# A change to a kernel

A Trainium2 kernel in raw Bass. Each change is traced through the code before it is run; then its result is given, and at the end why.

## The inputs

From the reference program:

~~~python
kernel_name = 'mk_conv_seq_d2_conv_nchw192_r2_618e9b'
~~~

The reference program's inputs, by name, type and shape:

~~~text
x: float32 [4, 96, 32, 32]
L0_conv_gamma: float32 [96]
L0_conv_beta: float32 [96]
L0_conv_W_in: float32 [96, 384]
L0_conv_conv_w: float32 [192, 4]
L0_conv_conv_b: float32 [192]
L0_conv_W_xproj: float32 [192, 38]
L0_conv_W_dt: float32 [6, 192]
L0_conv_b_dt: float32 [192]
L0_conv_A_log: float32 [192, 16]
L0_conv_D: float32 [192]
L0_conv_W_out: float32 [192, 96]
L1_conv_bn_gamma: float32 [96]
L1_conv_bn_beta: float32 [96]
L1_conv_qkv_w: float32 [288, 96]
L1_conv_qkv_b: float32 [288]
L1_conv_dm_w: float32 [49, 32, 7, 7]
L1_conv_dm_b: float32 [49]
L1_conv_rel_bias: float32 [49, 6]
L1_conv_proj_w: float32 [96, 96]
L1_conv_proj_b: float32 [96]
L1_conv_c1_w: float32 [384, 96]
L1_conv_c1_b: float32 [384]
L1_conv_c2_w: float32 [96, 384]
L1_conv_c2_b: float32 [96]
~~~

## The kernel

This version passes the check below. Parts that the changes do not touch are left out, as marked.

~~~python
from contextlib import ExitStack
import concourse.bass as bass
from concourse import mybir
import numpy as np
F32 = mybir.dt.float32
BF16 = mybir.dt.bfloat16
ALU = mybir.AluOpType
ACT = mybir.ActivationFunctionType
AX = mybir.AxisListType
B, C, H, W = 4, 96, 32, 32
L = H * W
HALF = L // 2
E_IN, N_ST, RANK, TAPS = 192, 16, 6, 4
PAD = TAPS - 1
E_LO, E_HI = 128, E_IN - 128
PAIR_ROWS = E_HI
LN_EPS = 1e-5
A_RING, H_RING, HC_RING, C_RING, SUM_LAG = 3, 3, 4, 4, 3
ROWS = 3 * 2 * N_ST + RANK
LOADS = [4, 7, 12, 8]
HEADS, HD, WIN = 6, 16, 7
K2 = WIN * WIN
R = WIN // 2
HP = H + 2 * R
V_ROW = HD * HP
IMAGES = B * HEADS
PAIRS = IMAGES // 2
TILES = IMAGES // 4
X4_ROWS = H + 4
X4_RING = 6
G_BANKS = 4
BN_EPS = 1e-5
BN_VAR, BN_DONE = 2 * B + 1, 2 * B + 7
L1_LOADS = [7, 12]
DVE_ROWS = (5, 5, 5, 5, 5, 4)
DVE_MLP = {(4, 4): ((0, 0),), (5, 0): ((0, 8),), (5, 1): ((1, 0),), (5, 2): ((1, 8), (2, 0)), (5, 3): ((2, 8),)}
LAST_TILE = [(HEADS * b + HEADS - 1) // 4 for b in range(B)]
def scan_order(ap, direction):
    return ap if direction == 0 else ap[:, ::-1]
def cols(th, n=HALF):
    return slice(th * n, (th + 1) * n)
TILE_ORDER = [("L", 0, 0), ("L", 1, 0), ("H", 0, 0), ("L", 0, 1), ("L", 1, 1), ("H", 0, 1),
              ("L", 2, 0), ("H", 1, 0), ("L", 3, 0), ("L", 2, 1), ("H", 1, 1), ("L", 3, 1)]
N_TILES = len(TILE_ORDER)
UNITS = N_TILES * N_ST
XR_SLOT = (0, 1, 2, 3, 4, 5, 3, 6, 0, 4, 1, 5)
XR_TILES = 7
STEPS = {"conv": TAPS, "xp": 2}
FIRST = [("cen", 0), ("var", 0), ("cen", 1), ("var", 1), ("conv", 0), ("conv", 2), ("xp", 0, 0), ("dt", 0),
         ("conv", 1)]
PLAN = [
# ... lines 52 to 68 left out
LAST = [("out", 5, 3, 0), ("out", 5, 3, 1)]
JOBS = [f + (th,) for f in FIRST for th in range(2)] + [p[1:] for p in PLAN] + LAST
DONE_AT = {p[1:]: p[0] + STEPS.get(p[1], 1) for p in PLAN}
CONVS = [j[1] for j in JOBS if j[0] == "conv" and j[2] == 0]
SEQS = [j[1:3] for j in JOBS if j[0] == "xp" and j[3] == 0]
SKIP_AT = (42, 60, 75, 142, 158, 171)
def group_tiles(g):
    return 6 * (g // 3) + g % 3, 6 * (g // 3) + g % 3 + 3
def tile_rows(t, b):
    return slice(0, E_LO) if TILE_ORDER[t][0] == "L" else slice(E_HI * (b % 2), E_HI * (b % 2) + E_HI)
def seq_slot(b, d):
    return 2 * (b % 2) + d
def tile_seqs(t):
    kind, i, d = TILE_ORDER[t]
    return [(i, d)] if kind == "L" else [(2 * i, d), (2 * i + 1, d)]
def tile_of(kind, i, d):
    return TILE_ORDER.index((kind, i, d))
def mamba(nc, t, x1, c_d):
    with ExitStack() as ctx:
        def sb(name, shape, dt=F32):
            return ctx.enter_context(nc.sbuf_tensor(name, shape, dt))
        def ps(name, shape):
            return ctx.enter_context(nc.psum_tensor(name, shape, F32))
        def sem(name):
            return ctx.enter_context(nc.semaphore(name))
# ... lines 94 to 130 left out
        left_dve = sem("left_dve")
# ... lines 132 to 142 left out
        soft = sem("soft")
# ... lines 144 to 156 left out
        def J(*job):
            return JOBS.index(job) + 1
        def bank(*job):
            return f_ps[:, J(*job) % 2, :]
        def left(eng, n):
            same = [j for j in JOBS[:n] if (j[0] == "out") == (JOBS[n - 1][0] == "out")]
            eng.wait_ge(left_dve if JOBS[n - 1][0] == "out" else left_act, len(same))
        def xr_of(t):
            return xr[:, XR_SLOT[t], :]
        def kind_of(t):
            return 0 if TILE_ORDER[t][0] == "L" else 1
        @block.sync
        def _(sp):
            def both(column, name):
                return [(column[:, 0:1], t[name][0:E_LO]), (column[0:E_HI, 1:2], t[name][E_LO:E_IN]),
                        (column[E_HI:128, 1:2], t[name][E_LO:E_IN])]
            groups = [
                [(x1[:, 0, :], t["x"][0]), (center[:, :, :], t["center"]), (norm[:, 0:1], t["gamma"]),
                 (norm[:, 1:2], t["beta"])],
                [(x1[:, 1, :], t["x"][1]),
                 (conv_w_rows.rearrange("p j e -> p (j e)"), t["conv_w"].to_broadcast([C, TAPS * E_IN])),
                 (w_in, t["W_in"][:, 0:E_IN]), (w_z[:, :], t["W_in"][:, E_IN:])] + both(conv_b, "conv_b"),
                [(w_x[:, 0, :], t["W_xproj"][0:E_LO]), (w_x[0:E_HI, 1, :], t["W_xproj"][E_LO:E_IN]),
                 (w_x[E_HI:128, 1, :], t["W_xproj"][E_LO:E_IN]), (w_dt[ROWS - RANK:ROWS, :], t["W_dt"]),
                 (pick_f, t["pick"]), (ident[:, :], t["ident"]), (a_neg[:, 0, :], t["A_log"][0:E_LO]),
                 (a_neg[0:E_HI, 1, :], t["A_log"][E_LO:E_IN]), (a_neg[E_HI:128, 1, :], t["A_log"][E_LO:E_IN])] +
                both(b_dt, "b_dt"),
                [(w_out[:, 0, :], t["W_out"][0:E_LO]), (w_out[0:E_HI, 1, :], t["W_out"][E_LO:E_IN]),
                 (w_out[E_HI:128, 1, :], t["W_out"][E_LO:E_IN])] + both(d_skip, "D") +
                [(x1[:, b, :], t["x"][b]) for b in (2, 3)],
            ]
            assert [len(g) for g in groups] == LOADS
            for group, done in zip(groups, loaded):
                for dst, src in group:
                    sp.dma_start(dst, src).then_inc(done, 16)
            for k in range(UNITS):
                tile, n = divmod(k, N_ST)
                if n == 0:
                    for b, d in tile_seqs(tile):
                        sp.wait_ge(c_stored[seq_slot(b, d)], 16 * (b // 2 + 1))
                if k >= C_RING:
                    sp.wait_ge(hc_done, k - C_RING + 1)
                kind, i, d = TILE_ORDER[tile]
                if kind == "L":
                    sp.dma_start(c_rep[:, k % C_RING, :], c_d[2 * i + d, n:n + 1, :].to_broadcast([128, L]))\
                        .then_inc(c_in[k % C_RING], 16)
                else:
                    for part in range(2):
                        sp.dma_start(c_rep[E_HI * part:E_HI * part + E_HI, k % C_RING, :],
                                     c_d[2 * (2 * i + part) + d, n:n + 1, :].to_broadcast([E_HI, L]))\
                            .then_inc(c_in[k % C_RING], 16)
        def c_loads(k):
            return sum(len(tile_seqs(i // N_ST)) for i in range(k % C_RING, k + 1, C_RING))
        @block.tensor
        def _(pe):
            def free(n):
                if n > 2:
                    left(pe, n - 2)
            def norm_job(name, b, th):
                n = J(name, b, th)
                free(n)
                if name == "cen":
                    pe.matmul(bank(name, b, th)[0:C, :], center[:, 0, :], x1[:, b, cols(th)], start=True,
                              stop=True).then_inc(job_done, 1)
                else:
                    pe.wait_ge(squared, 2 * b + th + 1)
                    pe.matmul(bank(name, b, th)[0:C, :], center[:, 1, :], var[:, cols(th)], start=True,
                              stop=True).then_inc(job_done, 1)
            def conv_job(tile, th, j):
# ... lines 226 to 228 left out
                if j == 0:
                    free(J("conv", tile, th))
                    pe.wait_ge(normalised, (i if kind == "L" else 2 * i + 1) + 1)
                if kind == "L":
                    mm = pe.matmul(out, w_taps[:, j, 0:E_LO], xn[:, i, s:s + HALF], start=(j == 0),
# ... lines 234 to 238 left out
                if j == TAPS - 1:
                    mm.then_inc(job_done, 1)
            def xp_job(b, d, th, part):
                out = bank("xp", b, d, th)[0:ROWS, :]
# ... lines 243 to 252 left out
            def dt_job(tile, th):
                n = J("dt", tile, th)
                free(n)
                rank = slice(ROWS - RANK, ROWS)
                for b, d in tile_seqs(tile):
                    left(pe, J("xp", b, d, 1))
                    w = w_dt[rank, 0:E_LO] if kind_of(tile) == 0 else w_dt[rank, E_LO:E_IN]
                    mm = pe.matmul(bank("dt", tile, th)[tile_rows(tile, b), :], w,
                                   dbc[rank, seq_slot(b, d), cols(th)], start=True, stop=True)
                mm.then_inc(job_done, 1)
            def z_job(g, th):
                n = J("z", g, th)
                free(n)
                tile = group_tiles(g)[0]
                for b, _ in tile_seqs(tile):
                    w = w_z[:, 0:E_LO] if kind_of(tile) == 0 else w_z[:, E_LO:E_IN]
                    mm = pe.matmul(bank("z", g, th)[tile_rows(tile, b), :], w,
                                   xn[:, b, PAD + th * HALF:PAD + th * HALF + HALF], start=True, stop=True)
                mm.then_inc(job_done, 1)
            def out_job(g, b, th):
                n = J("out", g, b, th)
                free(n)
                tile = group_tiles(g)[0]
                rows = tile_rows(tile, b)
                pe.wait_ge(gated, g + 1)
                pe.matmul(bank("out", g, b, th)[0:C, :], w_out[rows, kind_of(tile), :], y[rows, g % 3, cols(th)],
                          start=True, stop=True).then_inc(job_done, 1)
# ... lines 280 to 360 left out
        def _(act):
            def leave(job, out, src, func=ACT.Identity, **kw):
                act.wait_ge(job_done, J(*job))
                nc.scalar.activation(out, src, func, **kw).then_inc(left_act, 1)
            def xi(b, s):
                return xn[:, b, PAD + s.start:PAD + s.stop]
            def center_left(b, th):
                if b >= 1:
                    act.wait_ge(inverse, b)
                leave(("cen", b, th), xi(b, cols(th)), bank("cen", b, th)[0:C, :])
                left(act, J("cen", b, th))
                if b >= 1:
                    act.wait_ge(scaled, b)
                nc.scalar.activation(var[:, cols(th)], xi(b, cols(th)), ACT.Square).then_inc(squared, 1)
            def variance_left(b, th):
                leave(("var", b, th), var[:, cols(th)], bank("var", b, th)[0:C, :], ACT.Ln, bias=norm[:, 2:3])
                if th == 1:
                    left(act, J("var", b, 1))
                    nc.scalar.activation(var[:, :], var[:, :], ACT.Exp, scale=-0.5).then_inc(inverse, 1)
            def affine(b):
                act.wait_ge(scaled, b + 1)
                nc.scalar.activation(xi(b, cols(0, L)), xi(b, cols(0, L)), ACT.Identity, scale=norm[:, 0:1],
                                     bias=norm[:, 1:2]).then_inc(normalised, 1)
# ... lines 384 to 396 left out
            def silu(tile):
                left(act, J("conv", tile, 1))
                nc.scalar.activation(xr_of(tile), xr_of(tile), ACT.Silu).then_inc(xr_ready, 1)
# ... lines 400 to 412 left out
            def middle(b, d):
                slot, i = seq_slot(b, d), SEQS.index((b, d))
                act.wait_ge(st_rest, i + 1)
                if i:
                    act.wait_ge(st_done, i)
                nc.scalar.activation(st[64:96, slot, :], dbc[64:96, slot, :], ACT.Copy).then_inc(st_mid, 1)
                nc.scalar.activation(mid[0:32, :], dbc[0:32, slot, :], ACT.Copy).then_inc(st_mid, 1)
# ... lines 420 to 431 left out
            def softplus(tile):
                left(act, J("dt", tile, 1))
                nc.scalar.activation(t3[:, :], t3[:, :], ACT.Exp, scale=-1.0).then_inc(soft_act, 1)
                act.wait_ge(soft_act, 2 * tile + 1)
                nc.scalar.activation(t4[:, :], t3[:, :], ACT.Ln, bias=1.0).then_inc(soft_act, 1)
            def z_left(g, th):
                if g and th == 0:
                    act.wait_ge(gated, g)
                leave(("z", g, th), z[:, cols(th)], bank("z", g, th))
                if th == 1:
                    left(act, J("z", g, 1))
                    nc.scalar.activation(z[:, :], z[:, :], ACT.Silu).then_inc(z_ready, 1)
# ... lines 444 to 466 left out
            def decay(k):
                if k >= UNITS:
                    return
                tile, n = divmod(k, N_ST)
                if n == 0:
                    act.wait_ge(soft, 5 * tile + 4)
                if k >= A_RING:
                    act.wait_ge(scanned, k - A_RING + 1)
                nc.scalar.activation(a[:, k % A_RING, :], dt[:, tile % 2, :], ACT.Exp,
                                     scale=a_neg[:, kind_of(tile), n:n + 1]).then_inc(exp_done, 1)
            def copy_y(k):
                tile, n = divmod(k - SUM_LAG, N_ST)
                if n == 0 and 0 < tile <= N_TILES and TILE_ORDER[tile - 1][2] == 0:
                    g = 3 * ((tile - 1) // 6) + (tile - 1) % 3
                    act.wait_ge(summed, N_ST * tile)
                    if g >= 3:
                        for b, _ in tile_seqs(group_tiles(g - 3)[0]):
                            act.wait_ge(job_done, J("out", g - 3, b, 1))
                    nc.scalar.activation(y[:, g % 3, :], y_ps[:, :], ACT.Copy).then_inc(y_copied, 1)
            act.wait_ge(loaded[0], 16 * LOADS[0])
            act.wait_ge(set_up, 1)
# ... lines 488 to 520 left out
            for k in range(UNITS):
                copy_y(k)
                decay(k + 2)
                front(k)
        def scale_norm(engine, eng, b):
            eng.wait_ge(inverse, b + 1)
            engine.tensor_tensor(xn[:, b, PAD:PAD + L], xn[:, b, PAD:PAD + L], var[:, :], ALU.mult)\
                .then_inc(scaled, 1)
        def rest(engine, eng, i):
            b, d = SEQS[i]
            slot = seq_slot(b, d)
            eng.wait_ge(st_high, i + 1)
            eng.wait_ge(c_stored[slot], 16 * (b // 2 + 1))
            engine.tensor_tensor(dbc[0:96, slot, :], dbc[0:96, slot, :], st[:, slot, :], ALU.subtract)\
                .then_inc(st_rest, 1)
        def lowest(engine, eng, i):
            slot = seq_slot(*SEQS[i])
            eng.wait_ge(st_mid, 2 * i + 2)
            engine.tensor_tensor(st[0:32, slot, :], dbc[0:32, slot, :], mid[0:32, :], ALU.subtract)\
                .then_inc(st_done, 1)
        def soft_one(engine, eng, tile):
            eng.wait_ge(soft_act, 2 * tile + 2)
            if tile >= 2:
                eng.wait_ge(bu_done, N_ST * (tile - 1))
            engine.tensor_scalar(u[:, tile % 2, :], t3[:, :], 1.0, 1.0, ALU.add, ALU.subtract).then_inc(soft, 1)
        def soft_lost(engine, eng, tile):
            eng.wait_ge(soft, 5 * tile + 1)
            engine.tensor_tensor(t4[:, :], t4[:, :], u[:, tile % 2, :], ALU.subtract).then_inc(soft, 1)
        def soft_more(engine, eng, tile):
            eng.wait_ge(soft, 5 * tile + 2)
            engine.tensor_tensor(t4[:, :], t4[:, :], t3[:, :], ALU.add).then_inc(soft, 1)
        def soft_sum(engine, eng, tile):
            eng.wait_ge(soft, 5 * tile + 3)
            engine.tensor_tensor(dt[:, tile % 2, :], dt[:, tile % 2, :], t4[:, :], ALU.add).then_inc(soft, 1)
        def dt_times_x(engine, eng, tile):
            eng.wait_ge(soft, 5 * tile + 4)
            eng.wait_ge(xr_ready, CONVS.index(tile) + 1)
            engine.tensor_tensor(u[:, tile % 2, :], dt[:, tile % 2, :], xr_of(tile), ALU.mult).then_inc(soft, 1)
        @block.gpsimd
        def _(pool):
            def skip(g):
                f, r = group_tiles(g)
                pool.wait_ge(soft, 5 * (r + 1))
                nc.gpsimd.tensor_tensor(xr_of(f), xr_of(f), xr_of(r), ALU.add).then_inc(skip_sum, 1)
            def front(k):
                for at, name, *job in PLAN:
                    done = DONE_AT[(name, *job)]
                    if name == "xp" and job[2] == 1:
                        if done + 1 == k:
                            rest(nc.gpsimd, pool, SEQS.index(tuple(job[0:2])))
                        if done + 2 == k:
                            lowest(nc.gpsimd, pool, SEQS.index(tuple(job[0:2])))
                    if name == "dt" and job[1] == 1:
                        if done + 1 == k:
                            soft_one(nc.gpsimd, pool, job[0])
                        if done + 2 == k:
                            soft_lost(nc.gpsimd, pool, job[0])
                        if done + 3 == k:
                            soft_more(nc.gpsimd, pool, job[0])
                        if done + 4 == k:
                            soft_sum(nc.gpsimd, pool, job[0])
                        if done + 5 == k:
                            dt_times_x(nc.gpsimd, pool, job[0])
                    if name == "var" and job[1] == 1 and done + 1 == k:
                        scale_norm(nc.gpsimd, pool, job[0])
                if k in SKIP_AT:
                    skip(SKIP_AT.index(k))
            def read_out(k):
                pool.wait_ge(scanned, k + 1)
                pool.wait_ge(c_in[k % C_RING], 16 * c_loads(k))
                if k >= HC_RING:
                    pool.wait_ge(summed, k - HC_RING + 1)
                nc.gpsimd.tensor_tensor(hc[:, k % HC_RING, :], h[:, k % H_RING, :], c_rep[:, k % C_RING, :],
                                        ALU.mult).then_inc(hc_done, 1)
            for k in range(UNITS):
                read_out(k)
                front(k)
        @block.vector
        def _(dve):
            def add_out(g, b, th):
                dve.wait_ge(job_done, J("out", g, b, th))
                nc.vector.scalar_tensor_tensor(out=x1[:, b, cols(th)], in0=bank("out", g, b, th)[0:C, :], scalar=0.5,
                                               in1=x1[:, b, cols(th)], op0=ALU.mult, op1=ALU.add)\
                    .then_inc(left_dve, 1)
            def gate(g):
                f, r = group_tiles(g)
                kind = kind_of(f)
                dve.wait_ge(summed, N_ST * (r + 1))
                dve.wait_ge(skip_sum, g + 1)
                nc.vector.scalar_tensor_tensor(out=y_ps[:, :], in0=xr_of(f), scalar=d_skip[:, kind:kind + 1],
                                               in1=y_ps[:, :], op0=ALU.mult, op1=ALU.add).then_inc(y_skip, 1)
                dve.wait_ge(y_skip, g + 1)
                dve.wait_ge(z_ready, g + 1)
                nc.vector.tensor_tensor(y[:, g % 3, :], y_ps[:, :], z[:, :], ALU.mult).then_inc(gated, 1)
            def times_b(k):
                tile, n = divmod(k, N_ST)
                if n == 0:
                    dve.wait_ge(soft, 5 * (tile + 1))
                dve.wait_ge(spread, k + 1)
                nc.vector.tensor_tensor(bu[:, k % 2, :], bu[:, k % 2, :], u[:, tile % 2, :], ALU.mult)\
                    .then_inc(bu_done, 1)
            def scan(k):
                d = TILE_ORDER[k // N_ST][2]
                dve.wait_ge(exp_done, k + 1)
                dve.wait_ge(bu_done, k + 1)
                if k >= H_RING:
                    dve.wait_ge(hc_done, k - H_RING + 1)
                nc.vector.tensor_tensor_scan(
                    scan_order(h[:, k % H_RING, :], d), scan_order(a[:, k % A_RING, :], d),
                    scan_order(bu[:, k % 2, :], d), 0.0, ALU.mult, ALU.add).then_inc(scanned, 1)
            def front(k):
                for at, name, *job in PLAN:
                    if name == "out" and at == k:
                        add_out(*job)
                tile, n = divmod(k - SUM_LAG + 1, N_ST)
                if n == 0 and 0 < tile <= N_TILES and TILE_ORDER[tile - 1][2] == 1:
                    gate(3 * ((tile - 1) // 6) + (tile - 1) % 3)
# ... lines 638 to 652 left out
            dve.wait_ge(a_exp, 1)
            nc.vector.tensor_scalar(a_neg[:, :, :], a_neg[:, :, :], -1.0, None, ALU.mult).then_inc(set_up, 1)
            rest(nc.vector, dve, 0)
            soft_one(nc.vector, dve, 0)
# ... lines 657 to 670 left out
def attention(nc, t, x1, scratch):
    scores_d, v_d, o_d = scratch
    with ExitStack() as ctx:
        def sb(name, shape, dt=F32):
            return ctx.enter_context(nc.sbuf_tensor(name, shape, dt))
        def ps(name, shape):
            return ctx.enter_context(nc.psum_tensor(name, shape, F32))
        def sem(name):
            return ctx.enter_context(nc.semaphore(name))
# ... lines 680 to 698 left out
        x4 = sb("x4", [128, X4_RING, X4_ROWS, HP])
        sc = sb("sc", [128, 2, L])
        at = sb("at", [128, 2, K2, W])
        mx = sb("mx", [128, W])
        den = sb("den", [128, 2, W])
        vw = sb("vw", [128, 2, WIN, HD, HP])
        prod_v = sb("prod_v", [128, WIN, HD, W])
        prod_p = sb("prod_p", [128, WIN, HD, W])
        acc_v = sb("acc_v", [128, HD, W])
        acc_p = sb("acc_p", [128, HD, W])
        o_t = sb("o_t", [128, HD, W])
        o = sb("o", [C, L])
        up = sb("up", [128, 3, L])
        sc_ps = ps("sc_ps", [128, 2, 2, HALF])
        g_ps = ps("g_ps", [128, G_BANKS, HALF])
        loaded = [sem(f"l1_loaded{i}") for i in range(2)]
        padded = sem("padded")
# ... lines 716 to 718 left out
        job_done = sem("g_done")
        left_act = sem("left_act")
        left_dve = sem("left_dve")
        x4_in = [sem(f"x4_in{i}") for i in range(X4_RING // 2)]
        scored = sem("scored")
        sc_out = sem("sc_out")
# ... lines 725 to 727 left out
        at_in = [sem(f"at_in{i}") for i in range(2)]
        vw_in = [sem(f"vw_in{i}") for i in range(2)]
        soft = sem("soft")
        less = sem("less")
        exped = sem("exped")
        pv = sem("pv")
        pp = sem("pp")
        normed = sem("normed")
        o_stored = sem("o_stored")
        o_in = sem("o_in")
        out_s = sem("out_stored")
        block = ctx.enter_context(nc.Block())
        def pv_before(j):
            return sum(5 * n for n in DVE_ROWS[:j])
        def pp_before(j):
            return sum(5 * (WIN - n) - 1 for n in DVE_ROWS[:j])
        def job_list():
            seq = [("bias", m) for m in range(3)]
            for b in range(B):
                if b == 0:
                    seq += [("qkv", 0, i) for i in range(6)]
                for p in range(3 * b, 3 * b + 3):
                    if p == 3 * b and b + 1 < B:
                        seq += [("qkv", b + 1, i) for i in range(6)]
            seq += [("mlp", b, i) for b in range(B) for i in range(10)]
            return {name: n + 1 for n, name in enumerate(seq)}
        JOB = job_list()
        def by_dve(name):
            return name[0] == "bias" or name[0] == "mlp" and name[2] not in range(2, 8)
        def left(eng, name):
            mine = [n for n in JOB if by_dve(n) == by_dve(name)]
            eng.wait_ge(left_dve if by_dve(name) else left_act, mine.index(name) + 1)
        @block.sync
        def _(sp):
# ... lines 762 to 780 left out
                    .then_inc(sides, 16)
            def put_x4(p):
                b = p // 3
                if p % 3 == 0:
                    left(sp, ("qkv", b, 3))
                if p >= X4_RING // 2:
                    sp.wait_ge(scored, 2 * (p - X4_RING // 2) + 2)
                for i in range(2):
                    hd = 2 * (p % 3) + i
                    for j in range(4):
                        rows = X4_ROWS if j < 3 else H
                        sp.dma_start(x4[32 * j:32 * j + 32, (2 * p + i) % X4_RING, 0:rows, :],
                                     qk[32 * (hd % 4):32 * (hd % 4) + 32, hd // 4, b % 2, j:j + rows, :])\
                            .then_inc(x4_in[p % (X4_RING // 2)], 16)
            def store_v(b):
                left(sp, ("qkv", b, 5))
                for hd in range(HEADS):
                    sp.dma_start(v_d[HEADS * b + hd, R:R + H].rearrange("y c x -> c y x"),
                                 v[HD * hd:HD * hd + HD, b % 2, :, :]).then_inc(v_stored[b], 16)
            def load_tile(j):
                for i in range(2):
                    sp.wait_ge(sc_stored[i], 32 * (j + 1))
                if j >= 2:
                    sp.wait_ge(pv, pv_before(j - 1))
                    sp.wait_ge(pp, pp_before(j - 1))
                for i in range(4):
                    sp.dma_start(at[32 * i:32 * i + 32, j % 2, :, :],
                                 scores_d[4 * j + i].rearrange("k (y x) -> y k x", x=W)).then_inc(at_in[j % 2], 16)
                sp.wait_ge(sides, 32)
                for b in range(4 * j // HEADS, (4 * j + 3) // HEADS + 1):
# ... lines 811 to 816 left out
            def store_o(j):
                sp.wait_ge(normed, j + 1)
                for i in range(4):
                    sp.dma_start(o_d[4 * j + i].rearrange("c (y x) -> y c x", x=W), o_t[32 * i:32 * i + 32, :, :])\
                        .then_inc(o_stored, 16)
            def load_o(b):
                sp.wait_ge(o_stored, 64 * ((HEADS * b + HEADS - 1) // 4 + 1))
                if b:
                    sp.wait_ge(job_done, JOB["mlp", b - 1, 1])
                sp.dma_start(o[:, :], o_d[HEADS * b:HEADS * (b + 1)].rearrange("i c n -> (i c) n")).then_inc(o_in, 16)
# ... lines 827 to 852 left out
        def _(pe):
            def free(job):
                if job > G_BANKS:
                    left(pe, list(JOB)[job - G_BANKS - 1])
            def bank(job):
                return g_ps[:, job % G_BANKS, :]
            def qkv(b, i):
                n = JOB["qkv", b, i]
                free(n)
                m, th = i // 2, i % 2
                w = (slice(0, 128), slice(128, 192), slice(192, 288))[m]
                pe.matmul(bank(n)[0:w.stop - w.start, :], qkv_s[:, w], x1[:, b, cols(th)], start=True,
                          stop=True).then_inc(job_done, 1)
            def score(p):
                pe.wait_ge(x4_in[p % 3], 16 * 8 * (p // 3 + 1))
                for th in range(2):
                    if p >= 2:
                        pe.wait_ge(sc_out, 2 * (p - 2) + th + 1)
                    for dx in range(WIN):
                        for w, rows, y0 in ((w_up, 128, 0), (w_low, 96, 4)):
                            for i in range(2):
                                y = 16 * th + y0
                                mm = pe.matmul(sc_ps[64 * i:64 * i + 64, p % 2, th, :], w[:, dx, :],
                                               x4[0:rows, (2 * p + i) % X4_RING, y:y + 16, dx:dx + W],
                                               start=(dx == 0 and y0 == 0), stop=(dx == WIN - 1 and y0 == 4))
                    mm.then_inc(scored, 1)
            def mlp(b, i):
                n = JOB["mlp", b, i]
                free(n)
                if i < 2:
                    if i == 0:
                        pe.wait_ge(o_in, 16 * (b + 1))
                    pe.matmul(bank(n)[0:C, :], proj_w[:, :], o[:, cols(i)], start=True, stop=True)\
                        .then_inc(job_done, 1)
                elif i < 8:
                    m, th = (i - 2) % 3, (i - 2) // 3
                    left(pe, ("mlp", b, th))
                    pe.matmul(bank(n)[:, :], c1_w[:, 128 * m:128 * m + 128], x1[:, b, cols(th)], start=True,
                              stop=True).then_inc(job_done, 1)
                else:
                    th = i - 8
                    left(pe, ("mlp", b, 4 + 3 * th))
                    for m in range(3):
                        mm = pe.matmul(bank(n)[0:C, :], c2_w[:, m, :], up[:, m, cols(th)], start=(m == 0),
                                       stop=(m == 2))
                    mm.then_inc(job_done, 1)
            pe.wait_ge(loaded[0], 16 * L1_LOADS[0])
            pe.wait_ge(bn_step, BN_DONE)
            for m, w in enumerate((slice(0, 128), slice(128, 192), slice(192, 288))):
                n = JOB["bias", m]
                pe.matmul(bank(n)[0:w.stop - w.start, 0:1], qkv_w[:, w], bn_shift[:, :], start=True,
                          stop=True).then_inc(job_done, 1)
            for i in range(6):
                qkv(0, i)
            pe.wait_ge(loaded[1], 16 * L1_LOADS[1])
            for p in range(PAIRS):
                if p % 3 == 0 and p // 3 + 1 < B:
                    for i in range(6):
                        qkv(p // 3 + 1, i)
                score(p)
            for b in range(B):
                for i in range(10):
                    mlp(b, i)
        @block.scalar
        def _(act):
            def qkv(b, i):
                n = JOB["qkv", b, i]
                m, th = i // 2, i % 2
                act.wait_ge(job_done, n)
                y0 = 16 * th
                rows = (128, 64, C)[m]
                src = g_ps[0:rows, n % G_BANKS, :].rearrange("p (y x) -> p y x", x=W)
                if m < 2:
                    if b >= 2 and i == 0:
                        for s in x4_in:
                            act.wait_ge(s, 16 * 8 * (b - 1))
                    dst = qk[0:rows, m, b % 2, R + y0:R + y0 + 16, R:R + W]
                else:
                    if b >= 2 and th == 0:
                        act.wait_ge(v_stored[b - 2], 16 * HEADS)
                    dst = v[:, b % 2, y0:y0 + 16, R:R + W]
                nc.scalar.activation(dst, src, ACT.Identity, bias=qkv_bias[0:rows, m:m + 1],
                                     scale=qkv_scale[0:rows, m:m + 1]).then_inc(left_act, 1)
            def store_scores(p):
                if p == 0:
                    act.wait_ge(rel_ready, 1)
                for th in range(2):
                    act.wait_ge(scored, 2 * p + th + 1)
                    if p >= 2 and th == 0:
                        act.wait_ge(sc_stored[p % 2], 32 * (p // 2))
                    nc.scalar.activation(sc[:, p % 2, cols(th)], sc_ps[:, p % 2, th, :], ACT.Identity,
                                         bias=rel[:, p % 3:p % 3 + 1]).then_inc(sc_out, 1)
                act.wait_ge(sc_out, 2 * p + 2)
                for i in range(2):
                    act.dma_start(scores_d[2 * p + i], sc[64 * i:64 * i + K2, p % 2, :]).then_inc(sc_stored[p % 2], 16)
            def exps(j):
                act.wait_ge(less, j + 1)
                nc.scalar.activation(at[:, j % 2], at[:, j % 2], ACT.Exp).then_inc(exped, 1)
            def mlp(b):
                for i in range(2, 8):
                    n = JOB["mlp", b, i]
                    m, th = (i - 2) % 3, (i - 2) // 3
                    act.wait_ge(job_done, n)
                    nc.scalar.activation(up[:, m, cols(th)], g_ps[:, n % G_BANKS, :], ACT.Gelu,
                                         bias=c1_b[:, m:m + 1]).then_inc(left_act, 1)
            act.wait_ge(bn_step, BN_VAR)
            nc.scalar.activation(bn_scale[:, :], bn_mv[:, 1:2], ACT.Sqrt, bias=bn[:, 2:3]).then_inc(bn_step, 1)
            act.wait_ge(left_dve, 3)
            act.wait_ge(zeroed, 1)
            for i in range(6):
                qkv(0, i)
            for p in range(PAIRS):
                if p % 3 == 0 and p // 3 + 1 < B:
                    for i in range(6):
                        qkv(p // 3 + 1, i)
                if p % 2 == 0 and p:
                    exps(p // 2 - 1)
                store_scores(p)
            exps(TILES - 1)
            for b in range(B):
                mlp(b)
        def product(engine, j, dy, prod):
            e = at[:, j % 2, WIN * dy:WIN * dy + WIN, :].unsqueeze(2).broadcast_to([128, WIN, HD, W])
            win = vw[:, j % 2, dy]
            shifted = bass.AP(win.tensor, win.offset, [list(win.ap[0]), [1, WIN], [HP, HD], [1, W]])
            return engine.tensor_tensor(prod[:, :, :, :], shifted, e, ALU.mult)
        def fold(engine, eng, s, base, prod, acc, first):
            for n, (lo, hi) in enumerate((((0, 3), (4, 7)), ((0, 2), (2, 4)))):
                eng.wait_ge(s, base + n)
                engine.tensor_tensor(prod[:, lo[0]:lo[1]], prod[:, lo[0]:lo[1]], prod[:, hi[0]:hi[1]],
                                     ALU.add).then_inc(s, 1)
            eng.wait_ge(s, base + 2)
            if first:
                engine.tensor_tensor(acc[:, :, :], prod[:, 0], prod[:, 1], ALU.add).then_inc(s, 1)
                return
            engine.tensor_tensor(prod[:, 0], prod[:, 0], prod[:, 1], ALU.add).then_inc(s, 1)
            eng.wait_ge(s, base + 3)
            engine.tensor_tensor(acc[:, :, :], acc[:, :, :], prod[:, 0], ALU.add).then_inc(s, 1)
        @block.gpsimd
        def _(pool):
            nc.gpsimd.memset(qk[:, :, :, :, :], 0.0)
            nc.gpsimd.memset(v[:, :, :, :], 0.0).then_inc(zeroed, 1)
            nc.gpsimd.memset(zeros[:, :], 0.0).then_inc(zeroed, 1)
            for j in range(TILES):
                pool.wait_ge(soft, 3 * j + 1)
                pool.wait_ge(at_in[j % 2], 64 * (j // 2 + 1))
                nc.gpsimd.tensor_tensor(at[:, j % 2], at[:, j % 2],
                                        mx[:, :].unsqueeze(1).broadcast_to([128, K2, W]),
                                        ALU.subtract).then_inc(less, 1)
                pool.wait_ge(exped, j + 1)
                pool.wait_ge(vw_in[j % 2], 64 * (j // 2 + 1))
                for n, dy in enumerate(range(DVE_ROWS[j], WIN)):
                    base = pp_before(j) + max(5 * n - 1, 0)
                    if n == 0 and j:
                        pool.wait_ge(normed, j)
                    if base:
                        pool.wait_ge(pp, base)
                    product(nc.gpsimd, j, dy, prod_p).then_inc(pp, 1)
                    fold(nc.gpsimd, pool, pp, base + 1, prod_p, acc_p, n == 0)
        @block.vector
        def _(dve):
            nc.vector.memset(w_up[:, :, :], 0.0)
# ... lines 1015 to 1025 left out
            dve.wait_ge(bn_step, BN_VAR + 2)
            nc.vector.tensor_tensor(bn_scale[:, :], bn_scale[:, :], bn[:, 0:1], ALU.mult).then_inc(bn_step, 1)
            dve.wait_ge(bn_step, BN_VAR + 3)
            nc.vector.tensor_tensor(bn_shift[:, :], bn_mv[:, 0:1], bn_scale[:, :], ALU.mult).then_inc(bn_step, 1)
            dve.wait_ge(bn_step, BN_VAR + 4)
            nc.vector.tensor_tensor(bn_shift[:, :], bn[:, 1:2], bn_shift[:, :], ALU.subtract).then_inc(bn_step, 1)
            nc.vector.tensor_scalar(qkv_s[:, :], qkv_w[:, :], bn_scale[:, 0:1], None, ALU.mult).then_inc(bn_step, 1)
            for m, rows in enumerate((128, 64, C)):
                n = JOB["bias", m]
                dve.wait_ge(job_done, n)
                nc.vector.scalar_tensor_tensor(out=qkv_bias[0:rows, m:m + 1], in0=g_ps[0:rows, n % G_BANKS, 0:1],
                                               scalar=qkv_b[0:rows, m:m + 1], in1=qkv_scale[0:rows, m:m + 1],
                                               op0=ALU.add, op1=ALU.mult).then_inc(left_dve, 1)
            dve.wait_ge(loaded[1], 16 * L1_LOADS[1])
            nc.vector.tensor_scalar(rel[:, :], rel[:, :], dm_b[:, 0:1], None, ALU.add).then_inc(rel_ready, 1)
            def mlp_out(b, i):
                n = JOB["mlp", b, i]
                bias = proj_b if i < 2 else c2_b
                dve.wait_ge(job_done, n)
                if i >= 8:
                    left(dve, ("mlp", b, i - 8))
                nc.vector.scalar_tensor_tensor(out=x1[:, b, cols(i % 2)], in0=g_ps[0:C, n % G_BANKS, :],
                                               scalar=bias[:, 0:1], in1=x1[:, b, cols(i % 2)],
                                               op0=ALU.add, op1=ALU.add).then_inc(left_dve, 1)
            def maximum(j):
                dve.wait_ge(at_in[j % 2], 64 * (j // 2 + 1))
                if j:
                    dve.wait_ge(less, j)
                nc.vector.tensor_reduce(mx[:, :], at[:, j % 2].rearrange("p k x -> p x k"), AX.X, ALU.max)\
                    .then_inc(soft, 1)
            def tile(j):
                dve.wait_ge(exped, j + 1)
                nc.vector.tensor_reduce(den[:, 0, :], at[:, j % 2].rearrange("p k x -> p x k"), AX.X, ALU.add)\
                    .then_inc(soft, 1)
                dve.wait_ge(soft, 3 * j + 2)
                nc.vector.reciprocal(den[:, 1, :], den[:, 0, :]).then_inc(soft, 1)
                dve.wait_ge(vw_in[j % 2], 64 * (j // 2 + 1))
                for n, dy in enumerate(range(DVE_ROWS[j])):
                    base = pv_before(j) + max(5 * n - 1, 0)
                    if n == DVE_ROWS[j] - 1 and j + 1 < TILES:
                        maximum(j + 1)
                    for m, i in DVE_MLP.get((j, n), ()):
                        mlp_out(m, i)
                        mlp_out(m, i + 1)
                    if base:
                        dve.wait_ge(pv, base)
                    product(nc.vector, j, dy, prod_v).then_inc(pv, 1)
                    fold(nc.vector, dve, pv, base + 1, prod_v, acc_v, n == 0)
                base = pv_before(j + 1) - 1
                dve.wait_ge(pv, base)
                dve.wait_ge(pp, pp_before(j + 1))
                nc.vector.tensor_tensor(acc_v[:, :, :], acc_v[:, :, :], acc_p[:, :, :], ALU.add).then_inc(pv, 1)
                dve.wait_ge(pv, base + 1)
                dve.wait_ge(soft, 3 * j + 3)
                if j:
                    dve.wait_ge(o_stored, 64 * j)
                nc.vector.tensor_tensor(o_t[:, :, :], acc_v[:, :, :],
                                        den[:, 1, :].unsqueeze(1).broadcast_to([128, HD, W]),
                                        ALU.mult).then_inc(normed, 1)
            maximum(0)
            for j in range(TILES):
                tile(j)
            for i in (0, 1, 8, 9):
                mlp_out(B - 1, i)
def program(nc, t):
    scratch = (nc.dram_tensor("scores_d", (IMAGES, K2, L), F32, kind="Internal").ap(),
               nc.dram_tensor("v_d", (IMAGES, HP, HD, HP), F32, kind="Internal").ap(),
               nc.dram_tensor("o_d", (IMAGES, HD, L), F32, kind="Internal").ap())
    with nc.sbuf_tensor("x1", [C, B, L], F32) as x1:
        mamba(nc, t, x1, nc.dram_tensor("c_d", (2 * B, N_ST, L), F32, kind="Internal").ap())
        attention(nc, t, x1, scratch)
def constants():
    center = np.stack([np.eye(C) - 1.0 / C, np.full((C, C), 1.0 / C)], 1)
    q_scale = np.ones((128, 3))
    q_scale[:, 0:2] = np.tile(np.repeat([HD ** -0.5, 1.0], HD), 4)[:, None]
    return {"center": center, "ident": np.eye(128), "pick": np.tile(np.eye(2 * N_ST, N_ST), (3, 1)),
            "qkv_scale": q_scale}
def kernel(**inputs):
# ... lines 1104 to 1106 left out
    def col(v):
        return v.reshape(-1, 1)
# ... lines 1109 to 1126 left out
    for name, v in arrays.items():
        v = np.ascontiguousarray(v)
        feed[f"in_{name}"] = v
        t[name] = nc.dram_tensor(f"in_{name}", v.shape, F32, kind="ExternalInput").ap()
    t["out"] = nc.dram_tensor("out_x", (B, C, L), F32, kind="ExternalOutput").ap()
# ... lines 1132 to 1135 left out
~~~

## The check

Each version is built for the chip and then run in the instruction-level simulator with its race detector on. The run must end, and the outputs must be finite and agree with the reference within bounds. A version can fail by a data race, a semaphore race, a deadlock, NaN or inf, wrong values, a read of memory that it has not written, or a refusal by the build. The simulator fills memory that was never written with NaN and refuses most reads of bytes that still belong to an earlier tile.

## Change 1, to the kernel above

~~~diff
--- before.py
+++ after.py
@@ -28,12 +28,12 @@
 TILES = IMAGES // 4
 X4_ROWS = H + 4
 X4_RING = 6
-G_BANKS = 4
+G_BANKS = 2
 BN_EPS = 1e-5
 BN_VAR, BN_DONE = 2 * B + 1, 2 * B + 7
 L1_LOADS = [7, 12]
-DVE_ROWS = (5, 5, 5, 5, 5, 4)
-DVE_MLP = {(4, 4): ((0, 0),), (5, 0): ((0, 8),), (5, 1): ((1, 0),), (5, 2): ((1, 8), (2, 0)), (5, 3): ((2, 8),)}
+DVE_ROWS = (4, 4, 4, 4, 4, 4)
+DVE_MLP = {(4, 7): ((0, 0),), (5, 0): ((0, 8),), (5, 1): ((1, 0),), (5, 2): ((1, 8),), (5, 3): ((2, 0),), (5, 7): ((2, 8),)}
 LAST_TILE = [(HEADS * b + HEADS - 1) // 4 for b in range(B)]
 def scan_order(ap, direction):
     return ap if direction == 0 else ap[:, ::-1]
@@ -699,17 +699,19 @@
         x4 = sb("x4", [128, X4_RING, X4_ROWS, HP])
         sc = sb("sc", [128, 2, L])
         at = sb("at", [128, 2, K2, W])
-        mx = sb("mx", [128, W])
         den = sb("den", [128, 2, W])
         vw = sb("vw", [128, 2, WIN, HD, HP])
         prod_v = sb("prod_v", [128, WIN, HD, W])
         prod_p = sb("prod_p", [128, WIN, HD, W])
-        acc_v = sb("acc_v", [128, HD, W])
         acc_p = sb("acc_p", [128, HD, W])
         o_t = sb("o_t", [128, HD, W])
         o = sb("o", [C, L])
         up = sb("up", [128, 3, L])
-        sc_ps = ps("sc_ps", [128, 2, 2, HALF])
+        sc_ps = ps("sc_ps", [128, 2, HALF])
+        e_ps = ps("e_ps", [128, 3 * HALF])
+        acc_ps = ps("acc_ps", [128, HALF])
+        mx = e_ps[:, 3 * HALF - W:]
+        acc_v = acc_ps.rearrange("p (c x) -> p c x", x=W)
         g_ps = ps("g_ps", [128, G_BANKS, HALF])
         loaded = [sem(f"l1_loaded{i}") for i in range(2)]
         padded = sem("padded")
@@ -730,6 +732,7 @@
         soft = sem("soft")
         less = sem("less")
         exped = sem("exped")
+        e_copied = sem("e_copied")
         pv = sem("pv")
         pp = sem("pp")
         normed = sem("normed")
@@ -738,7 +741,11 @@
         out_s = sem("out_stored")
         block = ctx.enter_context(nc.Block())
         def pv_before(j):
-            return sum(5 * n for n in DVE_ROWS[:j])
+            return sum(8 * n for n in DVE_ROWS[:j])
+        def row_start(j, r):
+            return pv_before(j) + max(8 * r - 1, 0)
+        def e_rows(lo, hi):
+            return e_ps[:, WIN * W * lo:WIN * W * hi].rearrange("p (k x) -> p k x", x=W)
         def pp_before(j):
             return sum(5 * (WIN - n) - 1 for n in DVE_ROWS[:j])
         def job_list():
@@ -781,8 +788,8 @@
                     .then_inc(sides, 16)
             def put_x4(p):
                 b = p // 3
-                if p % 3 == 0:
-                    left(sp, ("qkv", b, 3))
+                if p % 3 != 1:
+                    left(sp, ("qkv", b, 1 if p % 3 == 0 else 3))
                 if p >= X4_RING // 2:
                     sp.wait_ge(scored, 2 * (p - X4_RING // 2) + 2)
                 for i in range(2):
@@ -866,13 +873,13 @@
             def score(p):
                 pe.wait_ge(x4_in[p % 3], 16 * 8 * (p // 3 + 1))
                 for th in range(2):
-                    if p >= 2:
-                        pe.wait_ge(sc_out, 2 * (p - 2) + th + 1)
+                    if p >= 1:
+                        pe.wait_ge(sc_out, 2 * (p - 1) + th + 1)
                     for dx in range(WIN):
                         for w, rows, y0 in ((w_up, 128, 0), (w_low, 96, 4)):
                             for i in range(2):
                                 y = 16 * th + y0
-                                mm = pe.matmul(sc_ps[64 * i:64 * i + 64, p % 2, th, :], w[:, dx, :],
+                                mm = pe.matmul(sc_ps[64 * i:64 * i + 64, th, :], w[:, dx, :],
                                                x4[0:rows, (2 * p + i) % X4_RING, y:y + 16, dx:dx + W],
                                                start=(dx == 0 and y0 == 0), stop=(dx == WIN - 1 and y0 == 4))
                     mm.then_inc(scored, 1)
@@ -906,10 +913,10 @@
                 qkv(0, i)
             pe.wait_ge(loaded[1], 16 * L1_LOADS[1])
             for p in range(PAIRS):
+                score(p)
                 if p % 3 == 0 and p // 3 + 1 < B:
                     for i in range(6):
                         qkv(p // 3 + 1, i)
-                score(p)
             for b in range(B):
                 for i in range(10):
                     mlp(b, i)
@@ -940,14 +947,21 @@
                     act.wait_ge(scored, 2 * p + th + 1)
                     if p >= 2 and th == 0:
                         act.wait_ge(sc_stored[p % 2], 32 * (p // 2))
-                    nc.scalar.activation(sc[:, p % 2, cols(th)], sc_ps[:, p % 2, th, :], ACT.Identity,
+                    nc.scalar.activation(sc[:, p % 2, cols(th)], sc_ps[:, th, :], ACT.Identity,
                                          bias=rel[:, p % 3:p % 3 + 1]).then_inc(sc_out, 1)
+                    if p % 2 == 0 and p and th == 0:
+                        exps(p // 2 - 1)
                 act.wait_ge(sc_out, 2 * p + 2)
                 for i in range(2):
                     act.dma_start(scores_d[2 * p + i], sc[64 * i:64 * i + K2, p % 2, :]).then_inc(sc_stored[p % 2], 16)
             def exps(j):
                 act.wait_ge(less, j + 1)
                 nc.scalar.activation(at[:, j % 2], at[:, j % 2], ACT.Exp).then_inc(exped, 1)
+                act.wait_ge(exped, j + 1)
+                if j:
+                    act.wait_ge(pv, row_start(j - 1, DVE_ROWS[j - 1] - 1) + 1)
+                nc.scalar.activation(e_rows(0, DVE_ROWS[j]), at[:, j % 2, 0:WIN * DVE_ROWS[j], :], ACT.Copy)\
+                    .then_inc(e_copied, 1)
             def mlp(b):
                 for i in range(2, 8):
                     n = JOB["mlp", b, i]
@@ -962,43 +976,41 @@
             for i in range(6):
                 qkv(0, i)
             for p in range(PAIRS):
+                store_scores(p)
                 if p % 3 == 0 and p // 3 + 1 < B:
                     for i in range(6):
                         qkv(p // 3 + 1, i)
-                if p % 2 == 0 and p:
-                    exps(p // 2 - 1)
-                store_scores(p)
             exps(TILES - 1)
             for b in range(B):
                 mlp(b)
-        def product(engine, j, dy, prod):
-            e = at[:, j % 2, WIN * dy:WIN * dy + WIN, :].unsqueeze(2).broadcast_to([128, WIN, HD, W])
+        def product(engine, j, dy, e, prod):
             win = vw[:, j % 2, dy]
             shifted = bass.AP(win.tensor, win.offset, [list(win.ap[0]), [1, WIN], [HP, HD], [1, W]])
-            return engine.tensor_tensor(prod[:, :, :, :], shifted, e, ALU.mult)
-        def fold(engine, eng, s, base, prod, acc, first):
+            return engine.tensor_tensor(prod[:, :, :, :], shifted,
+                                        e.unsqueeze(2).broadcast_to([128, WIN, HD, W]), ALU.mult)
+        def fold_p(pool, base, first):
             for n, (lo, hi) in enumerate((((0, 3), (4, 7)), ((0, 2), (2, 4)))):
-                eng.wait_ge(s, base + n)
-                engine.tensor_tensor(prod[:, lo[0]:lo[1]], prod[:, lo[0]:lo[1]], prod[:, hi[0]:hi[1]],
-                                     ALU.add).then_inc(s, 1)
-            eng.wait_ge(s, base + 2)
+                pool.wait_ge(pp, base + n)
+                nc.gpsimd.tensor_tensor(prod_p[:, lo[0]:lo[1]], prod_p[:, lo[0]:lo[1]], prod_p[:, hi[0]:hi[1]],
+                                        ALU.add).then_inc(pp, 1)
+            pool.wait_ge(pp, base + 2)
             if first:
-                engine.tensor_tensor(acc[:, :, :], prod[:, 0], prod[:, 1], ALU.add).then_inc(s, 1)
+                nc.gpsimd.tensor_tensor(acc_p[:, :, :], prod_p[:, 0], prod_p[:, 1], ALU.add).then_inc(pp, 1)
                 return
-            engine.tensor_tensor(prod[:, 0], prod[:, 0], prod[:, 1], ALU.add).then_inc(s, 1)
-            eng.wait_ge(s, base + 3)
-            engine.tensor_tensor(acc[:, :, :], acc[:, :, :], prod[:, 0], ALU.add).then_inc(s, 1)
+            nc.gpsimd.tensor_tensor(prod_p[:, 0], prod_p[:, 0], prod_p[:, 1], ALU.add).then_inc(pp, 1)
+            pool.wait_ge(pp, base + 3)
+            nc.gpsimd.tensor_tensor(acc_p[:, :, :], acc_p[:, :, :], prod_p[:, 0], ALU.add).then_inc(pp, 1)
+        def sum_v(dve, base, first):
+            for n in range(1 if first else 0, WIN):
+                dve.wait_ge(pv, base + n - (1 if first else 0))
+                nc.vector.tensor_tensor(acc_v, prod_v[:, 0] if first and n == 1 else acc_v, prod_v[:, n],
+                                        ALU.add).then_inc(pv, 1)
         @block.gpsimd
         def _(pool):
             nc.gpsimd.memset(qk[:, :, :, :, :], 0.0)
             nc.gpsimd.memset(v[:, :, :, :], 0.0).then_inc(zeroed, 1)
             nc.gpsimd.memset(zeros[:, :], 0.0).then_inc(zeroed, 1)
             for j in range(TILES):
-                pool.wait_ge(soft, 3 * j + 1)
-                pool.wait_ge(at_in[j % 2], 64 * (j // 2 + 1))
-                nc.gpsimd.tensor_tensor(at[:, j % 2], at[:, j % 2],
-                                        mx[:, :].unsqueeze(1).broadcast_to([128, K2, W]),
-                                        ALU.subtract).then_inc(less, 1)
                 pool.wait_ge(exped, j + 1)
                 pool.wait_ge(vw_in[j % 2], 64 * (j // 2 + 1))
                 for n, dy in enumerate(range(DVE_ROWS[j], WIN)):
@@ -1007,8 +1019,8 @@
                         pool.wait_ge(normed, j)
                     if base:
                         pool.wait_ge(pp, base)
-                    product(nc.gpsimd, j, dy, prod_p).then_inc(pp, 1)
-                    fold(nc.gpsimd, pool, pp, base + 1, prod_p, acc_p, n == 0)
+                    product(nc.gpsimd, j, dy, at[:, j % 2, WIN * dy:WIN * dy + WIN, :], prod_p).then_inc(pp, 1)
+                    fold_p(pool, base + 1, n == 0)
         @block.vector
         def _(dve):
             nc.vector.memset(w_up[:, :, :], 0.0)
@@ -1051,8 +1063,11 @@
                 dve.wait_ge(at_in[j % 2], 64 * (j // 2 + 1))
                 if j:
                     dve.wait_ge(less, j)
-                nc.vector.tensor_reduce(mx[:, :], at[:, j % 2].rearrange("p k x -> p x k"), AX.X, ALU.max)\
+                nc.vector.tensor_reduce(mx, at[:, j % 2].rearrange("p k x -> p x k"), AX.X, ALU.max)\
                     .then_inc(soft, 1)
+                dve.wait_ge(soft, 3 * j + 1)
+                nc.vector.tensor_tensor(at[:, j % 2], at[:, j % 2], mx.unsqueeze(1).broadcast_to([128, K2, W]),
+                                        ALU.subtract).then_inc(less, 1)
             def tile(j):
                 dve.wait_ge(exped, j + 1)
                 nc.vector.tensor_reduce(den[:, 0, :], at[:, j % 2].rearrange("p k x -> p x k"), AX.X, ALU.add)\
@@ -1060,31 +1075,35 @@
                 dve.wait_ge(soft, 3 * j + 2)
                 nc.vector.reciprocal(den[:, 1, :], den[:, 0, :]).then_inc(soft, 1)
                 dve.wait_ge(vw_in[j % 2], 64 * (j // 2 + 1))
-                for n, dy in enumerate(range(DVE_ROWS[j])):
-                    base = pv_before(j) + max(5 * n - 1, 0)
-                    if n == DVE_ROWS[j] - 1 and j + 1 < TILES:
-                        maximum(j + 1)
-                    for m, i in DVE_MLP.get((j, n), ()):
+                dve.wait_ge(e_copied, j + 1)
+                for dy in range(DVE_ROWS[j]):
+                    base = row_start(j, dy)
+                    for m, i in DVE_MLP.get((j, dy), ()):
                         mlp_out(m, i)
                         mlp_out(m, i + 1)
                     if base:
                         dve.wait_ge(pv, base)
-                    product(nc.vector, j, dy, prod_v).then_inc(pv, 1)
-                    fold(nc.vector, dve, pv, base + 1, prod_v, acc_v, n == 0)
+                    product(nc.vector, j, dy, e_rows(dy, dy + 1), prod_v).then_inc(pv, 1)
+                    sum_v(dve, base + 1, dy == 0)
                 base = pv_before(j + 1) - 1
                 dve.wait_ge(pv, base)
                 dve.wait_ge(pp, pp_before(j + 1))
-                nc.vector.tensor_tensor(acc_v[:, :, :], acc_v[:, :, :], acc_p[:, :, :], ALU.add).then_inc(pv, 1)
+                nc.vector.tensor_tensor(acc_v, acc_v, acc_p[:, :, :], ALU.add).then_inc(pv, 1)
                 dve.wait_ge(pv, base + 1)
                 dve.wait_ge(soft, 3 * j + 3)
                 if j:
                     dve.wait_ge(o_stored, 64 * j)
-                nc.vector.tensor_tensor(o_t[:, :, :], acc_v[:, :, :],
+                nc.vector.tensor_tensor(o_t[:, :, :], acc_v,
                                         den[:, 1, :].unsqueeze(1).broadcast_to([128, HD, W]),
                                         ALU.mult).then_inc(normed, 1)
             maximum(0)
             for j in range(TILES):
                 tile(j)
+                for m, i in DVE_MLP.get((j, WIN), ()):
+                    mlp_out(m, i)
+                    mlp_out(m, i + 1)
+                if j + 1 < TILES:
+                    maximum(j + 1)
             for i in (0, 1, 8, 9):
                 mlp_out(B - 1, i)
 def program(nc, t):
~~~

### Trace

1. The hunks in order.
   - Constants: `G_BANKS` goes from 4 to 2, `DVE_ROWS` is all 4s, and `DVE_MLP` is re-keyed with row 7 meaning "after the tile".
   - Buffers: `mx` and `acc_v` leave SBUF. `sc_ps` drops to two halves. `e_ps` (1536 fp32) and `acc_ps` are new in PSUM, and `mx` is the last 32 columns of `e_ps`.
   - Semaphore `e_copied` is new. `pv_before` uses 8 per row. `row_start` and `e_rows` are new.
   - `put_x4` waits for qkv job 1 at `p % 3 == 0` and job 3 at `p % 3 == 2`.
   - `score` uses one score buffer and waits on pair p-1. On PE and ACT the order becomes score or store first, then qkv.
   - `exps` moves into `store_scores` and also copies to `e_ps`.
   - `product`, `fold_p` and `sum_v` replace the shared fold. Pool loses its subtract and `maximum` gains it. `maximum(j + 1)` moves after `tile(j)`.

2. PSUM space. `sc_ps` takes 2 banks, `e_ps` 6144 B = 3, `acc_ps` 1 and `g_ps` 2: eight in all. The old sum was 4 + 4 = 8, so no further PSUM tensor can be hidden in the left-out lines. The sum fits 16 KiB per partition.

3. Operand legality. Does any VectorE instruction take two PSUM tensors? The Trainium skill's PSUM page says a second one reads as zeros.
   - `product` takes `vw` (SBUF) and `e_rows` (PSUM).
   - `sum_v` takes `acc_v` (PSUM) and `prod_v` (SBUF), and its first step is `prod_v[:, 0]` + `prod_v[:, 1]`.
   - The subtract takes `at` and `mx`; the last two operations pair `acc_v` with `acc_p` and with `den`.
   One PSUM input each, all fp32. Pool touches only `at`, `prod_p` and `acc_p`, all SBUF.

4. `pv` counts. The first row gives 1 product + 6 adds = 7; the others give 1 + 7 = 8. Four rows give 31, and the closing add makes 32 = 8*4. `row_start(j, 1)` is +7 and `row_start(j, 3)` is +23, both matching. In the first row `sum_v` waits `base + n - 1`, which is base+0 at n=1, the product just issued. Pool: 3 rows give 4 + 5 + 5 = 14 = `5 * 3 - 1`. Counts agree.

5. Is `e_ps` overwritten while DVE reads it? ACT waits `pv` at `row_start(j - 1, 3) + 1` = pv_before + 24, the last product of tile j-1. DVE waits `e_copied` j+1 before its first read. The columns used are 0..895, which is banks 0 and 1 of `e_ps`; `mx` sits at 1504..1535 in bank 2 and is touched by DVE alone. No bank collision there.

6. `at` and `mx` hand-over. `maximum(j)` waits `at_in`, reduces, waits `soft` 3j+1, subtracts, and increments `less`. `exps(j)` waits `less` j+1; Pool waits `exped` j+1, which covers the removed `at_in` and `soft` waits. The next reduce waits `less` j before reusing `mx`. The ACT copy is a second reader of `at`, but DVE waits `e_copied` before raising `pv`, and `load_tile(j)` waits `pv_before(j - 1)`, so the reload follows the copy. Closed.

7. `put_x4` with the weaker wait. Heads 0..3 have `hd // 4` = 0 and come from qkv jobs 0 and 1 (m = 0). Heads 4 and 5, at `p % 3 == 2`, need m = 1, jobs 2 and 3. `left` for ("qkv", b, 1) is 6b+2 on `left_act`, and ACT runs qkv in that order. The data needed is waited for.

8. Score buffer. PE waits `sc_out` 2(p-1)+th+1 before rewriting half th; ACT raises it when its read of pair p-1 finishes. The same half is one bank, so no other engine is in it.

9. Could `exps` inside `store_scores(p)` lock up? At p=2 it needs `less` 1, then `at_in[0]`, then `sc_stored` 32 on both slots, which pairs 0 and 1 have produced. At p=10 it needs `maximum(4)`, after tile 3, whose images belong to batches 2 and 3; their qkv jobs were issued after pairs 3 and 6. The SP main loop is left out, so its order cannot be checked; the printed waits form no cycle.

10. MLP schedule. After tile 4, `mlp_out(0, 0)` needs PE past `score(11)`; `exps(5)` comes after that and needs `maximum(5)`, issued next on DVE. At (5, 0), `mlp_out(0, 8)` needs ACT's `mlp(0)`, which follows `exps(5)`, already run since tile 5 waited on `exped`. At (5, 3), batch 2 needs tile 4 stored, and `normed` 5 precedes it. No cycle in the printed lines.

11. The `g_ps` ring at two banks. `bank(job)` is `g_ps[:, job % G_BANKS, :]`. `free(job)` for job > 2 waits for `list(JOB)[job - 3]`, that is job n-2. Who calls `free`? `qkv` and `mlp` do. The bias loop does not:
   `for m, w in enumerate(...)`: `n = JOB["bias", m]`, then `pe.matmul(bank(n)[0:w.stop - w.start, 0:1], ...)`.
   Its jobs are 1, 2, 3. With four banks these were slots 1, 2, 3, all distinct. With two banks they are slots 1, 0, 1, so job 3 writes the slot of job 1.

12. Does anything order job 3 after DVE's read of job 1? DVE does `dve.wait_ge(job_done, n)` and then reads `g_ps[0:rows, n % G_BANKS, 0:1]` for m=0 with n=1: slot 1, partitions 0..127, column 0. PE waits `loaded[0]` and `bn_step` at `BN_DONE` before the loop, both earlier than any bias read, and nothing between the three matmuls. Job 3 writes slot 1, partitions 0..95, column 0. `job_done` only makes DVE wait for PE; `left_dve` is the reverse edge, and its first PE wait is in `qkv(0, 0)`, job 4, which waits for job 2. That comes after job 3 is issued.

13. Consequence of step 12. The read of job 1 and the write of job 3 touch the same bytes on two engines with no semaphore path. The PSUM page calls simultaneous access to one bank and quadrant a collision. If PE wins, `qkv_bias` column 0 would also receive the bias of the third weight slice. The diff has no hunk on the bias loop, and it is printed in full.

14. Do later jobs have the same hole? Job 4 goes to slot 0 after job 2 has left; job 5 to slot 1 after `left` of job 3. From there each reuse waits. The hole is the bias triple alone.

15. Weighing. Space, operand rules, counts and the new `e_ps` hand-over all hold, and no printed cycle appears. The bias matmul of job 3 against DVE's read of job 1 is unordered on every schedule and comes early in `attention`, before any attention tile. Wrong values would be only a consequence. The forecast is a data race on bank 1 of `g_ps`.

Verdict before the run: it fails with a data race (chance of passing: 4 in 100).

### Result

The version failed with a data race.

~~~text
PsumBankConflict: PSUM bank conflict (core 0): DVE READ(g_ps) and the earlier PE WRITE(g_ps) both use PSUM bank 7, partitions 0-31, and nothing orders them: the earlier instruction is PE instruction #1151 and engine DVE is only synchronized with PE instructions through #1149.
Prior Instruction I-5738 :  PE Matmult out=[dt.float32@g_ps_set+512:[[1024, 96], [1, 1]]] in=[dt.float32@bn_shift_set:[[1, 96], [1, 1]], dt.float32@qkv_w_set+192:[[288, 96], [1, 96]]] start_tensor_calc=True stop_tensor_calc=True tile_size=(128, 128) tile_position=(0, 0)  update:S[g_done]++1
Current Instruction I-7077 : DVE TensorScalarPtr wait:S[g_done]>=1 out=[dt.float32@qkv_bias_set:[[3, 128], [1, 1]]] in=[dt.float32@g_ps_set+512:[[1024, 128], [1, 1]], dt.float32@qkv_b_set:[[3, 128], [1, 1]], dt.float32@qkv_scale_set:[[3, 128], [1, 1]]] op0=AluOpType.add reverse0=False op1=AluOpType.mult reverse1=False apply_transpose=False is_tensor_scalar_addr=False is_scalar_tensor_tensor=True is_tensor_tensor_scan=False negate_second_output=False  update:S[left_dve]++1
~~~

## Trying a fix

Steps 11 to 13 found it: I-5738 is bias job 3 on PE (#1151), I-7077 is DVE's read of job 1, synchronized only through #1149, both at `g_ps` +512, PSUM bank 7. The bias loop must wait for `left_dve` 1 before job 3; `free(n)` supplies exactly that.

~~~diff
--- before.py
+++ after.py
@@ -908,4 +908,5 @@
             for m, w in enumerate((slice(0, 128), slice(128, 192), slice(192, 288))):
                 n = JOB["bias", m]
+                free(n)
                 pe.matmul(bank(n)[0:w.stop - w.start, 0:1], qkv_w[:, w], bn_shift[:, :], start=True,
                           stop=True).then_inc(job_done, 1)
~~~

`free(n)` waits only for job 3, on `left_dve` 1, which DVE raises after needing only job 1, so no cycle arises. Jobs 4 and 5 already wait for jobs 2 and 3. No count or space changes. The risk left is a hidden second fault: with one score buffer and `exps` inside `store_scores`, the left-out SP order of `put_x4` and `load_tile` could lock up. Chance of passing: 85 in 100.

The patched version passed the check.

The pass confirms that one wait before bias job 3 cures the fault in the simulator; the patched version was not run on a chip. The call waits for nothing at jobs 1 and 2. What it gives up is the overlap of job 3 with DVE's read of job 1. A third bank for `g_ps` would need more PSUM, and step 2 leaves none. The doubt about left-out SP lines was marked as a risk, and no lock-up showed.

## Why change 1 failed

The deciding rule is in the code: a ring slot that another engine reads may be written again only where the write is ordered after that earlier reader, by a wait of its own or through other waits. The Trainium skill's PSUM page adds that two engines must not be in one bank and quadrant at once. Before the change only the depth of four kept the three bias jobs apart. A chip could meet this fault: overlap raises `PSUM_COLLISION`, and if job 3 lands first, `start=True` makes it overwrite the result of job 1 in partitions 0 to 95 before DVE reads it.

The trace in hindsight. The forecast was right and by the true cause. Steps 11 and 12 decided it.

False words:
- Step 3, "Pool touches only `at`, `prod_p` and `acc_p`": `product` also reads `vw`, and Pool memsets `qk`, `v` and `zeros`.
- Step 9, "tile 3, whose images belong to batches 2 and 3": tile 3 holds images 12 to 15, batch 2 only; tile 4 spans both.

Step 9 left the SP loop open. The patched version's pass closes the doubts about cycles and the `e_ps` hand-over in the simulator, and no second fault showed.

To carry over. When a ring of buffers is made smaller, recompute the slot of every job that uses it, and check that each job which now reuses a slot is ordered after the earlier reader, directly or through other waits, including set-up jobs that never called the ring's wait because the old depth kept them apart.
